# A change to a kernel

A Trainium2 kernel in raw Bass. Each change is traced through the code before it is run; then its result is given, and at the end why.

## The inputs

The reference program's inputs, by name, type and shape:

~~~text
L0_attn_x: float32 [16, 256, 128]
L0_attn_ln_g: float32 [128]
L0_attn_ln_b: float32 [128]
L0_attn_w_qkv: float32 [1024, 128]
L0_attn_w_out: float32 [128, 512]
L0_ffn_router_w: float32 [128, 8]
L0_ffn_router_b: float32 [8]
L0_ffn_sw1: float32 [128, 256]
L0_ffn_sb1: float32 [256]
L0_ffn_sw2: float32 [256, 128]
L0_ffn_sb2: float32 [128]
L0_ffn_rw1: float32 [8, 128, 256]
L0_ffn_rb1: float32 [8, 256]
L0_ffn_rw2: float32 [8, 256, 128]
L0_ffn_rb2: float32 [8, 128]
L1_attn_ln_w: float32 [128]
L1_attn_ln_b: float32 [128]
L1_attn_uv_w: float32 [640, 128]
L1_attn_uv_b: float32 [640]
L1_attn_gamma: float32 [2, 128]
L1_attn_beta: float32 [2, 128]
L1_attn_w: float32 [127]
L1_attn_o_w: float32 [128, 256]
L1_attn_o_b: float32 [128]
L1_ffn_gate_w: float32 [32, 128]
L1_ffn_gate_bias: float32 [32]
L1_ffn_expert_gate: float32 [32, 64, 128]
L1_ffn_expert_up: float32 [32, 64, 128]
L1_ffn_expert_down: float32 [32, 128, 64]
L1_ffn_shared_gate: float32 [128, 128]
L1_ffn_shared_up: float32 [128, 128]
L1_ffn_shared_down: float32 [128, 128]
~~~

## The kernel

This version passes the check below. Parts that the changes do not touch are left out, as marked.

~~~python
from contextlib import ExitStack
import numpy as np
import concourse.bass as bass
from concourse import mybir
F32 = mybir.dt.float32
F32R = mybir.dt.float32r
BF16 = mybir.dt.bfloat16
ALU = mybir.AluOpType
ACT = mybir.ActivationFunctionType
AX_X = mybir.AxisListType.X
P = 128
SEQS, SEQ, D = 16, 256, 128
G = 2
TOK = G * SEQ
TILES = TOK // P
STEPS = SEQS // G
HEADS, DH, WINDOW = 8, 64, 128
PAIRS = HEADS // 2
E0, HID0 = 8, 256
E1, HID1 = 32, 64
CH1 = E1 * HID1 // P
GROUPS = 4
GE = 256
RING = 4
EPS = 1e-5
MASKED = -3.0e38
TAKEN = -3.0e38
PAIR_SWAP = [i ^ 1 for i in range(32)]
C_LN0G, C_LN0B, C_B1, C_UVB, C_GAMMA, C_BETA, C_OB, C_LN1G, C_LN1B = 0, 1, 2, 20, 23, 25, 27, 28, 29
COLS = 30
OVERLAPS = [("qr2", "qa1"), ("qr3", "qa1"), ("kr2", "qs1"), ("kr3", "qs1"),
            ("qr1", "vrow0"), ("kr1", "vrow1"), ("rtmp1", "bs"), ("rtmp1", "orow"),
            ("pw0", "kb"), ("pw1", "kk0"), ("pw1", "kk1"),
            ("at", "sgl0"), ("at", "sgl1"), ("at", "sgl2"), ("at", "zr"), ("at", "ut0"), ("zr", "ut0"),
            ("atc", "uw0"), ("atc", "uw1"), ("atc", "uw2"), ("atc", "y0r"), ("atc", "ut1"), ("y0r", "ut1"),
            ("pt0", "hh0"), ("pt0", "hh1"), ("pt1", "hh2"), ("pt1", "lay"),
            ("pw0", "hid0"), ("pw0", "hid1"), ("pw1", "hid2"), ("pw1", "hid3"),
            ("kb", "hid0"), ("kb", "hid1"), ("kk0", "hid2"), ("kk0", "hid3"),
            ("kk1", "hid2"), ("kk1", "hid3"), ("z1c", "gt0")]
SHARED = {}
for a_, b_ in OVERLAPS:
    SHARED.setdefault(a_, []).append(b_)
    SHARED.setdefault(b_, []).append(a_)
class Line:
    def __init__(self, name, sem, unit, before, per_step):
        self.name, self.sem, self.unit = name, sem, unit
        self.before = before
        self.per_step = per_step
        self.base = 0
        self.count = 0
    def mark(self, instruction):
        instruction.then_inc(self.sem, self.unit)
        self.count += 1
        return (self, self.count)
def dry_counts():
    return {"before": {}, "per_step": {}, "free": {}, "made": {}}
def two_layers(nc, A, out, counts):
    pe, act, dve, pool, sp = nc.tensor, nc.scalar, nc.vector, nc.gpsimd, nc.sync
    ctx = ExitStack()
    with ctx:
        def sb(name, shape, dt=F32):
            return ctx.enter_context(nc.sbuf_tensor(name, shape, dt))
        def line(name, unit=1):
            n = Line(name, ctx.enter_context(nc.semaphore("s_" + name)), unit,
                     counts["before"].get(name, 1), counts["per_step"].get(name, 10))
            lines.append(n)
            return n
        lines = []
        PE, AC, DV, PL = line("pe"), line("act"), line("dve"), line("pool")
        XIN, WSC0, WSC1, OUT = line("x", 16), line("scratch0", 16), line("scratch1", 16), line("out", 16)
        WB = [line(f"wb{n}", 16) for n in range(RING)]
        STAGE = [Line(f"stage{n}", ctx.enter_context(nc.semaphore(f"s_stage{n}")), 16, 0, 0)
# ... lines 73 to 75 left out
        def load(name, shape, src=None, dt=F32):
            t = sb("w_" + name, shape, dt)
            resident[name] = (t, A[name] if src is None else src)
            return t
        xin = sb("xin", [P, TILES, D])
        cols = load("cols", [P, COLS])
        wqk = load("wqk", [P, HEADS * DH])
        wv = load("wv", [P, HEADS * DH])
# ... lines 84 to 92 left out
        vb = load("vb", [P, GE], A["vb"].partition_broadcast(P))
        rope1 = load("rope1", [P, 2, SEQ])
        wo1 = load("wo1", [P, 2, D])
        sd = load("sd", [P, P])
# ... lines 97 to 115 left out
        y0c, y1c = sb("y0c", [P, 2, TOK], F32R), sb("y1c", [P, 2, TOK], F32R)
        z0c, z1c = sb("z0c", [P, TOK]), sb("z1c", [P, TOK])
        lg0 = sb("lg0", [P, TILES, E0])
        mx0 = sb("mx0", [P, TILES])
        pr0 = sb("pr0", [P, TILES, E0])
        sm0 = sb("sm0", [P, TILES])
        gt0, eq0 = (z1c[:, h * SEQ:(h + 1) * SEQ].rearrange("p (t e f) -> p t e f", e=E0, f=E0)
                    for h in range(2))
        rk0 = sb("rk0", [P, TILES * E0])
# ... lines 125 to 131 left out
        kr = sb("kr", [P, PAIRS, TOK])
# ... lines 133 to 160 left out
        ut = [at[:, 3, :, :].rearrange("p h d -> p (h d)"), atc[:, 3, :]]
        qa1, qs1 = qr[:, 2:4, :], kr[:, 2:4, :]
        kb, kk = (pw[:, i, :, :].rearrange("p (g j) k -> p g j k", g=G) for i in range(2))
        vrow = [qk[:, 1, :].rearrange("p (b e) -> p b e", e=GE) for qk in (qr, kr)]
        bs = rtmp[:, 1, :]
        orow = rtmp[:, 1, :].rearrange("p (t d) -> p t d", d=D)
        gu = sb("gu", [P, 2, TOK])
# ... lines 168 to 170 left out
        ps = ctx.enter_context(nc.psum_tensor("ps", [P, 8, 512], F32))
        scratch0 = nc.dram_tensor("scratch0", (E0, TOK), F32).ap()
        scratch1 = nc.dram_tensor("scratch1", (E1, TOK), F32).ap()
        carriers = {e: ctx.enter_context(nc.semaphore(f"s_carrier{n}")) for n, e in enumerate((dve, sp))}
        def carry(eng):
            eng.sem_inc(carriers[eng], 1)
        step = [None]
        seen = {}
        free = {}
        made = {}
        def wait(eng, *marks):
            for ln, c in marks:
                if seen.get((eng, ln), -1 << 30) >= c:
                    continue
                seen[eng, ln] = c
                if step[0] is None:
                    eng.wait_ge(ln.sem, (ln.base + c) * ln.unit)
                else:
                    eng.wait_ge(ln.sem, step[0] * (ln.per_step * ln.unit) + (ln.before + c) * ln.unit)
                    if eng is sp:
                        carry(sp)
        def last_time(table, name):
            if step[0] is None:
                return []
            then = counts[table].get(name, {})
            return [(ln, then[ln.name] - ln.per_step) for ln in lines if ln.name in then]
        def wait_free(eng, *names):
            for n in [x for n in names for x in (n, *SHARED.get(n, ()))]:
                wait(eng, *(free[n] if n in free else last_time("free", n)))
        def wait_made(eng, *names):
            for n in names:
                wait(eng, *(made[n] if n in made else last_time("made", n)))
        def put(eng, instruction):
            return own[eng].mark(instruction)
        def so_far(eng):
            return (own[eng], own[eng].count)
        loaded, arrived = {}, set()
        for n, (name, (t, src)) in enumerate(resident.items()):
            s = ctx.enter_context(nc.semaphore("s_w_" + name))
            (sp, act)[n % 2].dma_start(t[tuple(slice(None) for _ in t.shape)], src).then_inc(s, 16)
            loaded[name] = s
            if n == 1:
                made["x"] = [XIN.mark(sp.dma_start(xin[:, :, :], A["x"][0]))]
        def need(eng, *names):
            for n in names:
                if (eng, n) not in arrived:
                    arrived.add((eng, n))
                    eng.wait_ge(loaded[n], 16)
        m = put(pool, pool.memset(ident[:, :], 0.0))
# ... lines 220 to 234 left out
        BANK = {f"b{i}": ps[:, i, :] for i in range(8)}
        def product(bank, lhs, rhs, start=True, stop=True):
            return pe.matmul(BANK[bank], lhs, rhs, start=start, stop=stop)
        def long_product(bank, high, low, cols_, start=True, stop=True):
            pe.matmul(BANK[bank], high, cols_[:, 0, :], start=start, stop=False)
            pe.matmul(BANK[bank], high, cols_[:, 1, :], start=False, stop=False)
            return pe.matmul(BANK[bank], low, cols_[:, 0, :], start=False, stop=stop)
        def split(parts, whole):
            high, low = parts
            m = put(pool, pool.tensor_copy(high, whole))
            wait(pool, m)
            return put(pool, pool.tensor_tensor(low, whole, high.bitcast(F32), ALU.subtract))
        def spread(ap, dims):
            return bass.AP(tensor=ap.tensor, offset=ap.offset, ap=[list(ap.ap[0])] + [list(d) for d in dims])
        def seqs(ap):
            return ap.rearrange("p (g t) -> p g t", g=G)
        def layer_norm(layer, src, dst, source, target):
# ... lines 252 to 258 left out
            wait(dve, m)
            m = put(dve, dve.tensor_scalar(ve[:, layer, :], mv[:, layer, :, 1], EPS, None, ALU.add))
            wait(pool, m)
            m = put(pool, pool.tensor_tensor(rstd[:, layer, :], ve[:, layer, :], half_power[:, :],
# ... lines 263 to 266 left out
            for t in range(TILES):
                m = put(dve, dve.tensor_scalar(dst[:, t, :], src[:, t, :], mv[:, layer, t, 0:1],
                                               rstd[:, layer, t:t + 1], ALU.subtract, ALU.mult))
            made[target] = [m]
            free.setdefault(source, []).append(m)
        def to_cols(bank, src, source, dst, target, affine=None):
            wait_made(pe, source)
            wait_free(pe, bank)
            for t in range(TILES):
                m = pe.transpose(BANK[bank][:, t * P:(t + 1) * P], src[:, t, :], ident[:, :])
            m = put(pe, m)
            free.setdefault(source, []).append(m)
            wait(act, m)
            wait_free(act, target)
            if affine is None:
                m = put(act, act.activation(dst[:, 0, :], BANK[bank], ACT.Copy))
                wait(dve, m)
                m = put(dve, dve.tensor_tensor(dst[:, 1, :], BANK[bank], dst[:, 0, :].bitcast(F32),
                                               ALU.subtract))
            else:
                need(act, "cols")
                g, b = affine
                m = put(act, act.activation(dst[:, :], BANK[bank], ACT.Identity,
                                            bias=cols[:, b:b + 1], scale=cols[:, g:g + 1]))
            free[bank] = [m]
            made[target] = [m]
        def to_rows(bank, bias):
            wait_made(act, "sum")
            wait_free(act, "lay")
            if bias is None:
                m = put(act, act.activation(lay[:, :], BANK["b7"], ACT.Copy))
            else:
                m = put(act, act.activation(lay[:, :], BANK["b7"], ACT.Identity, bias=bias, scale=1.0))
            free["b7"] = [m]
            yield
# ... lines 302 to 308 left out
        def rank_below_two(gt, eq, rk, value, n):
# ... lines 310 to 314 left out
            m = put(dve, dve.tensor_tensor(eq[:, :, :, :], eq[:, :, :, :],
                                           spread(tri[:, :, :], [(0, TILES), (E0, n), (1, n)]), ALU.mult))
            wait(dve, m)
            m = put(dve, dve.tensor_tensor(gt[:, :, :, :], gt[:, :, :, :], eq[:, :, :, :], ALU.add))
            wait(dve, m)
            m = put(dve, dve.tensor_reduce(rk[:, :], gt[:, :, :, :].rearrange("p t e f -> p (t e) f"),
                                           AX_X, ALU.add))
            wait(dve, m)
            return m
        def route0():
            need(pe, "rw0")
            wait_made(pe, "y0c")
            wait_free(pe, "b7")
# ... lines 328 to 332 left out
            m = put(pe, m)
            need(dve, "rb0", "tri")
            wait(dve, m)
            m = put(dve, dve.tensor_tensor(lg0[:, :, :], BANK["b7"][:, 0:TILES * E0].rearrange(
                "p (t e) -> p t e", e=E0), spread(rb0[:, :], [(0, TILES), (1, E0)]), ALU.add))
            free["b7"] = [m]
            wait(dve, m)
# ... lines 340 to 346 left out
            wait(dve, m)
            m = put(dve, dve.tensor_reduce(sm0[:, :], pr0[:, :, :], AX_X, ALU.add))
            wait(dve, m)
            m = put(dve, dve.reciprocal(mx0[:, :], sm0[:, :]))
            wait(dve, m)
            m = put(dve, dve.tensor_tensor(pr0[:, :, :], pr0[:, :, :],
                                           spread(mx0[:, :], [(1, TILES), (0, E0)]), ALU.mult))
            wait(dve, m)
            yield
# ... lines 356 to 358 left out
            m = put(dve, dve.scalar_tensor_tensor(
                out=wr0[:, :, :].rearrange("p t e -> p (t e)"), in0=rk0[:, :], scalar=2.0,
                in1=pr0[:, :, :].rearrange("p t e -> p (t e)"), op0=ALU.is_lt, op1=ALU.mult))
            yield
            wait(pe, m)
            wait_free(pe, "b7")
            for t in range(TILES):
                m = pe.transpose(BANK["b7"][0:E0, t * P:(t + 1) * P], wr0[:, t, :], ident[:, :])
            m = put(pe, m)
            free["wr0"] = [m]
            wait(act, m)
            wait_free(act, "wt0")
            m = put(act, act.activation(wt0[0:E0, :], BANK["b7"][0:E0, :], ACT.Copy))
            made["wt0"] = [m]
            free["b7"] = [m]
            wait(sp, m)
            wait_free(sp, "scratch0")
            w = WSC0.mark(sp.dma_start(scratch0, wt0[0:E0, :]))
            free["wt0"] = [w]
            wait(sp, w)
            free["scratch0"] = []
            for n in range(E0 // 2):
                wait_free(sp, f"wb{n}")
                src = bass.AP(tensor=scratch0.tensor, offset=2 * n * TOK,
                              ap=[[0, P], [TOK, 2], [1, TOK]])
                m = WB[n].mark(sp.dma_start(wb[:, 2 * n:2 * n + 2, :], src))
                free["scratch0"].append(m)
                made[f"wb{n}"] = [m]
        def project(p, bank):
            s = p % 2
            need(pe, "wqk")
            wait_made(pe, "z0c")
            wait_free(pe, bank)
            m = put(pe, product(bank, wqk[:, p * P:(p + 1) * P], z0c[:, :]))
            if p == PAIRS - 1:
                free["z0c"] = [m]
            wait(act, m)
            wait_free(act, f"qka{s}")
            m = put(act, act.activation(qka[:, s, :], BANK[bank], ACT.Copy))
            free[bank] = [m]
            yield
            wait(dve, m)
            wait_free(dve, f"qks{s}")
            carry(dve)
            sh = put(dve, dve.stream_shuffle(qks[:, s, :], qka[:, s, :], PAIR_SWAP))
            need(dve, "rope0")
            need(pool, "rope0")
            def table(i):
                return spread(rope0[:, i, :], [(0, G), (1, SEQ)])
            wait(pool, sh)
            wait_free(pool, f"kr{p}", f"qr{p}")
            t1 = put(pool, pool.tensor_tensor(seqs(kr[:, p, :]), seqs(qks[:, s, :]), table(1), ALU.mult))
            t2 = put(pool, pool.tensor_tensor(seqs(qr[:, p, :]), seqs(qks[:, s, :]), table(3), ALU.mult))
            wait_free(dve, f"rtmp{s}")
            c1 = put(dve, dve.tensor_tensor(seqs(rtmp[:, s, :]), seqs(qka[:, s, :]), table(0), ALU.mult))
            wait(dve, c1)
            c2 = put(dve, dve.tensor_tensor(seqs(qka[:, s, :]), seqs(qka[:, s, :]), table(2), ALU.mult))
            free[f"qks{s}"] = [t2]
            yield
            wait(dve, c2, t1)
            k_ = put(dve, dve.tensor_tensor(kr[:, p, :], kr[:, p, :], rtmp[:, s, :], ALU.add))
            wait(dve, t2)
            q_ = put(dve, dve.tensor_tensor(qr[:, p, :], qr[:, p, :], qka[:, s, :], ALU.add))
            free[f"rtmp{s}"], free[f"qka{s}"] = [k_], [q_]
            made[f"rope{p}"] = [q_]
        def values(t, bank):
            need(pe, "wv")
            wait_made(pe, "z0c")
            wait_free(pe, bank)
            m = put(pe, product(bank, z0c[:, t * P:(t + 1) * P], wv[:, :]))
            wait(act, m)
            wait_free(act, f"vr{t}")
            m = put(act, act.activation(vr[:, t, :, 0:DH], BANK[bank].rearrange(
                "p (h d) -> p h d", d=DH), ACT.Copy))
            free[bank] = [m]
            made[f"vr{t}"] = [m]
        units = [(g, p) for p in range(PAIRS) for g in range(G)]
        def scores(u):
            g, p = units[u]
            r = u % 2
            wait_free(pe, f"b{2 * r}", f"b{2 * r + 1}")
            for par in range(2):
                pe.matmul(ps[:, 2 * r + par, P:3 * P], short_ident[:, :],
                          mask[:, :, :].rearrange("p q k -> p (q k)"), start=True, stop=False,
                          skip_group_check=True)
            wait_made(pe, f"rope{p}")
            for qt in range(2):
                for par in range(2):
                    rows = slice(64 * par, 64 * par + 64)
                    q0 = g * SEQ + qt * P
                    m = pe.matmul(ps[:, 2 * r + par, qt * SEQ:(qt + 1) * SEQ], qr[rows, p, q0:q0 + P],
                                  kr[rows, p, g * SEQ:(g + 1) * SEQ], start=False, stop=True,
                                  skip_group_check=True)
            m = put(pe, m)
            if g == G - 1:
                free[f"qr{p}"] = free[f"kr{p}"] = [m]
            wait(dve, m)
            wait_free(dve, f"nmax{r}")
            m = put(dve, dve.tensor_reduce(
                nmax[:, r, :], ps[:, 2 * r:2 * r + 2, :].rearrange("p b (q k) -> p (b q) k", k=SEQ),
                AX_X, ALU.max, negate=True))
            wait(act, m)
            wait_free(act, f"pw{r}")
            for j in range(4):
                m = put(act, act.activation(
                    pw[:, r, j, :], ps[:, 2 * r + j // 2, (j % 2) * SEQ:(j % 2 + 1) * SEQ], ACT.Exp,
                    bias=nmax[:, r, j:j + 1], scale=1.0))
            free[f"b{2 * r}"] = free[f"b{2 * r + 1}"] = [m]
            free[f"nmax{r}"] = [m]
            made[f"pw{r}"] = [m]
        def turn(u):
            r = u % 2
            wait_made(pe, f"pw{r}")
            made[f"pt{r}"] = []
            for par in range(2):
                bank = f"b{4 + par}"
                wait_free(pe, bank)
                for j in range(4):
                    qt, kt = j // 2, j % 2
                    m = pe.transpose(BANK[bank][:, j * P:(j + 1) * P],
                                     pw[:, r, 2 * par + qt, kt * P:(kt + 1) * P], ident[:, :])
                m = put(pe, m)
                free[f"pw{r}"] = [m]
                dst = pt[:, r, 4 * par:4 * par + 4, :].rearrange("p a q -> p (a q)")
                eng = act if par or u % 2 else dve
                wait(eng, m)
                wait_free(eng, f"pt{r}")
                if eng is act:
                    m = put(act, act.activation(dst, BANK[bank], ACT.Copy))
                else:
                    m = put(dve, dve.tensor_copy(dst, BANK[bank]))
                free[bank] = [m]
                made[f"pt{r}"].append(m)
        def weigh(u):
            g, p = units[u]
            r = u % 2
            wait_made(pe, f"pt{r}", f"vr{2 * g}", f"vr{2 * g + 1}")
            wait_free(pe, "b6")
            for j in range(4):
                par, qt = j // 2, j % 2
                for kt in range(2):
                    m = pe.matmul(BANK["b6"][:, j * (DH + 1):(j + 1) * (DH + 1)],
                                  pt[:, r, 4 * par + 2 * qt + kt, :],
                                  vr[:, 2 * g + kt, 2 * p + par, :], start=kt == 0, stop=kt == 1)
            m = put(pe, m)
            free[f"pt{r}"] = [m]
            free[f"vr{2 * g}"] = free[f"vr{2 * g + 1}"] = [m]
            o = BANK["b6"][:, 0:4 * (DH + 1)].rearrange("p (j d) -> p j d", d=DH + 1)
            wait(dve, m)
            m = put(dve, dve.reciprocal(rden[:, :], o[:, :, DH]))
            wait(dve, m)
            if u == 0:
                wait_free(dve, "at")
            dst = at[:, 2 * g:2 * g + 2, 2 * p:2 * p + 2, :].rearrange("p q h d -> p h q d")
            m = put(dve, dve.tensor_tensor(
                dst, o[:, :, 0:DH].rearrange("p (h q) d -> p h q d", q=2),
                spread(rden[:, :], [(2, 2), (1, 2), (0, DH)]), ALU.mult))
            free["b6"] = [m]
            made["at"] = [m]
        def attention_cols(c):
            bank = f"b{4 + c % 2}"
            wait_made(pe, "at")
            wait_free(pe, bank)
            for t in range(TILES):
                m = pe.transpose(BANK[bank][:, t * P:(t + 1) * P],
                                 at[:, t, 2 * c:2 * c + 2, :].rearrange("p h d -> p (h d)"), ident[:, :])
            m = put(pe, m)
            free["at"] = [m]
            if c == 0:
                wait_free(act, "atc")
                wait_free(dve, "atc")
            if c % 2:
                wait(act, m)
                m = put(act, act.activation(atc[:, c, :], BANK[bank], ACT.Copy))
            else:
                wait(dve, m)
                m = put(dve, dve.tensor_copy(atc[:, c, :], BANK[bank]))
            free[bank] = [m]
            made[f"atc{c}"] = [m]
        def up0(e):
            for c in range(2):
                i = 2 * e + c
                k = (2 * ((e + 1) % (E0 + 1)) + c) % 4
                bank = f"b{k}"
                wait_made(pe, "y0c", "w1")
                wait_free(pe, bank)
                m = put(pe, long_product(bank, w1[:, 0, e, c * P:(c + 1) * P],
                                         w1[:, 1, e, c * P:(c + 1) * P], y0c))
                if e == E0 - 1:
                    free["y0c"] = [m]
                wait(act, m)
                wait_free(act, f"hid{k}")
                m = put(act, act.activation(hid[:, k, :], BANK[bank], ACT.Gelu,
                                            bias=cols[:, C_B1 + i:C_B1 + i + 1], scale=1.0))
                free[bank] = [m]
                if e < E0:
                    eng = pool if c else dve
                    wait(eng, m)
                    wait_made(eng, f"wb{e // 2}")
                    m = put(eng, eng.tensor_tensor(hid[:, k, :], hid[:, k, :], wb[:, e, :], ALU.mult))
                    if e % 2:
                        free[f"wb{e // 2}"] = [m] if c == 0 else [*free[f"wb{e // 2}"], m]
                made[f"hid{k}"] = [m]
        def down0(e):
            for c in range(2):
                k = (2 * ((e + 1) % (E0 + 1)) + c) % 4
                need(pe, "w2")
                wait_made(pe, f"hid{k}")
                if e == E0 and c == 0:
                    wait_free(pe, "b7")
                m = put(pe, product("b7", w2[:, e, c, :], hid[:, k, :], start=e == E0 and c == 0,
                                    stop=e == E0 - 1 and c == 1))
                free[f"hid{k}"] = [m]
            made["sum"] = [m]
        def layer0(side, late=lambda e: None):
            n = len(units)
            early = [route0(), project(2, "b7"), project(3, "b7")]
            for i in range(n):
                scores(i)
                if i == 0:
                    for t in range(TILES):
                        values(t, f"b{4 + t}")
                if i >= 1:
                    turn(i - 1)
                if i >= 2:
                    weigh(i - 2)
                for gen, at_ in ((1, (1, 1, 2)), (2, (3, 3, 4)), (0, (2, 3, 5, 6))):
                    for _ in range(at_.count(i)):
                        next(early[gen], None)
                if i == n - 1:
                    side()
            for gen in early:
                for _ in gen:
                    pass
            side()
            turn(n - 1)
            weigh(n - 2)
            up0(E0)
            weigh(n - 1)
            up0(0)
            side()
            attention_cols(0)
            attention_cols(1)
            down0(E0)
            attention_cols(2)
            attention_cols(3)
            side()
            up0(1)
            need(pe, "wo0", "b2")
            for c in range(4):
                wait_made(pe, f"atc{c}")
                m = product("b7", wo0[:, c, :], atc[:, c, :], start=False, stop=False)
            free["atc"] = [put(pe, m)]
            wait_made(pe, "wt0")
            free["wt0"].append(put(pe, product("b7", b2[:, :], wt0[:, :], start=False, stop=False)))
            for e in range(E0):
                down0(e)
                if e + 2 < E0:
                    up0(e + 2)
                side()
                late(e)
        def route1():
            need(pe, "gw")
            wait_made(pe, "y1c")
            wait_free(pe, "b7")
            n = TILES * E1
            for t in range(TILES):
                for part in range(2):
                    m = pe.matmul(BANK["b7"][:, t * E1:(t + 1) * E1],
                                  y1c[:, part, t * P:(t + 1) * P].bitcast(F32), gw[:, :],
                                  start=part == 0, stop=part == 1)
            m = put(pe, m)
            wait(act, m)
            m = put(act, act.activation(er1[:, :], BANK["b7"][:, 0:n], ACT.Exp, scale=-1.0))
            free["b7"] = [m]
            yield
            yield
            need(dve, "gb", "tri")
            wait(dve, m)
            m = put(dve, dve.tensor_scalar(er1[:, :], er1[:, :], 1.0, None, ALU.add))
            wait(dve, m)
            m = put(dve, dve.reciprocal(sc1[:, :, :].rearrange("p t e -> p (t e)"), er1[:, :]))
            wait(dve, m)
            m = put(dve, dve.tensor_tensor(ch1[:, :, :], sc1[:, :, :],
                                           spread(gb[:, :], [(0, TILES), (1, E1)]), ALU.add))
            wait(dve, m)
            flat = ch1[:, :, :].rearrange("p t (g e) -> p (t g) e", g=GROUPS)
            carry(dve)
            for i in range(TILES * GROUPS):
                m = put(dve, dve.max(top[:, i, :], flat[:, i, :]))
            wait(dve, m)
            m = put(dve, dve.tensor_tensor(gs1[:, :, :].rearrange("p t g -> p (t g)"),
                                           top[:, :, 0], top[:, :, 1], ALU.add))
            wait(dve, m)
            yield
            rank_below_two(gt1, eq1, rk1, gs1[:, :, :], GROUPS)
            m = put(dve, dve.tensor_scalar(gm1[:, :], rk1[:, :], 2.0, None, ALU.is_lt))
            wait(dve, m)
            mk = mk1[:, :, :].rearrange("p t (g e) -> p (t g) e", g=GROUPS)
            m = put(dve, dve.tensor_tensor(mk, flat, spread(gm1[:, :], [(1, TILES * GROUPS),
                                                                        (0, E1 // GROUPS)]), ALU.mult))
            wait(dve, m)
            m = put(dve, dve.tensor_scalar(mk1[:, :, :], mk1[:, :, :], 0.0, None, ALU.add))
            wait(dve, m)
            yield
# ... lines 664 to 672 left out
            wait(dve, m)
            m = put(dve, dve.tensor_tensor(mr1[:, :, :], mr1[:, :, :], sc1[:, :, :], ALU.mult))
            wait(dve, m)
            m = put(dve, dve.tensor_reduce(sm1[:, :], mr1[:, :, :], AX_X, ALU.add))
            wait(dve, m)
            m = put(dve, dve.tensor_scalar(sm1[:, :], sm1[:, :], 1e-20, None, ALU.add))
            wait(dve, m)
            m = put(dve, dve.reciprocal(sm1[:, :], sm1[:, :]))
            wait(dve, m)
            wait_free(dve, "wr1")
            m = put(dve, dve.scalar_tensor_tensor(
                out=wr1[:, :, :], in0=mr1[:, :, :], scalar=2.5,
                in1=spread(sm1[:, :], [(1, TILES), (0, E1)]), op0=ALU.mult, op1=ALU.mult))
            yield
            yield
            wait(pe, m)
            wait_free(pe, "b6")
            for t in range(TILES):
                m = pe.transpose(BANK["b6"][0:E1, t * P:(t + 1) * P], wr1[:, t, :], ident[:, :])
            m = put(pe, m)
            free["wr1"] = [m]
            wait(act, m)
            wait_free(act, "wt1")
            m = put(act, act.activation(wt1[:, :], BANK["b6"][0:E1, :], ACT.Copy))
            free["b6"] = [m]
            wait(sp, m)
            wait_free(sp, "scratch1")
            free["scratch1"] = []
            w = WSC1.mark(sp.dma_start(scratch1, wt1[:, :]))
            free["wt1"] = [w]
            made["scratch1"] = [w]
        def spread_weights(n):
            k = n % RING
            wait_made(sp, "scratch1")
            wait_free(sp, f"wb{k}")
            for par in range(2):
                src = bass.AP(tensor=scratch1.tensor, offset=(4 * n + par) * TOK,
                              ap=[[0, 64], [2 * TOK, 2], [1, TOK]])
                m = WB[k].mark(sp.dma_start(wb[64 * par:64 * par + 64, 2 * k:2 * k + 2, :], src))
            free["scratch1"].append(m)
            made[f"wb{k}"] = [m]
        def gated_unit():
            need(pe, "uvw")
            need(act, "cols")
            wait_made(pe, "z1c")
            for c, dst in ((2, bs[:, :]), (0, ut[0]), (1, ut[1])):
                bank = f"b{(4, 5, 6)[c]}"
                wait_free(pe, bank)
                m = put(pe, product(bank, uvw[:, c * P:(c + 1) * P], z1c[:, :]))
                wait(act, m)
                wait_free(act, "bs" if c == 2 else f"ut{c}")
                m = put(act, act.activation(dst, BANK[bank], ACT.Silu,
                                            bias=cols[:, C_UVB + c:C_UVB + c + 1], scale=1.0))
                free[bank] = [m]
                if c == 2:
                    bs_ready = m
                    yield
            u_ready = m
            yield
            need(dve, "cols", "rope1")
            need(pool, "rope1")
            def table(i):
                return spread(rope1[:, i, :], [(0, G), (1, SEQ)])
            wait(dve, bs_ready)
            wait_free(dve, "qa1", "qs1")
            for i in range(2):
                m = put(dve, dve.tensor_scalar(qa1[:, i, :], bs[:, :], cols[:, C_GAMMA + i:C_GAMMA + i + 1],
                                               cols[:, C_BETA + i:C_BETA + i + 1], ALU.mult, ALU.add))
            free["bs"] = [m]
            wait(dve, m)
            turned = []
            for i in range(2):
                carry(dve)
                m = put(dve, dve.stream_shuffle(qs1[:, i, :], qa1[:, i, :], PAIR_SWAP))
                wait(pool, m)
                turned.append(put(pool, pool.tensor_tensor(seqs(qs1[:, i, :]), seqs(qs1[:, i, :]),
                                                           table(1), ALU.mult)))
            yield
            for h in range(2):
                bank = f"b{4 + h}"
                wait_free(pe, bank)
                for t in range(2):
                    tt = 2 * h + t
                    m = pe.matmul(BANK[bank][:, t * GE:(t + 1) * GE], z1c[:, tt * P:(tt + 1) * P],
                                  uvw[:, 3 * P:5 * P], start=True, stop=True)
                m = put(pe, m)
                need(dve, "vb")
                wait(dve, m)
                wait_free(dve, f"vrow{h}")
                v = vrow[h][:, :, :]
                m = put(dve, dve.tensor_tensor(v, BANK[bank].rearrange("p (t e) -> p t e", e=GE),
                                               spread(vb[:, :], [(0, 2), (1, GE)]), ALU.add))
                free[bank] = [m]
                wait(act, m)
                v_ready = put(act, act.activation(v, v, ACT.Silu))
            free["z1c"] = [so_far(pe)]
            yield
            for i in range(2):
                m = put(dve, dve.tensor_tensor(seqs(qa1[:, i, :]), seqs(qa1[:, i, :]), table(0), ALU.mult))
            wait(dve, m)
            for i in range(2):
                wait(dve, turned[i])
                m = put(dve, dve.tensor_tensor(qa1[:, i, :], qa1[:, i, :], qs1[:, i, :], ALU.add))
            free["qs1"] = [m]
            yield
            wait(pe, m)
            need(dve, "relb")
            kk_ready = []
            r = relb[:, :, :]
            flipped = bass.AP(tensor=r.tensor, offset=r.offset + SEQ - 1,
                              ap=[list(r.ap[0]), [SEQ, 2], [-1, SEQ]])
            for g in range(G):
                bank = f"b{4 + g}"
                wait_free(pe, bank)
                for jb in range(2):
                    j0 = g * SEQ + jb * P
                    m = pe.matmul(BANK[bank][:, jb * SEQ:(jb + 1) * SEQ], qa1[:, 1, j0:j0 + P],
                                  qa1[:, 0, g * SEQ:(g + 1) * SEQ], start=True, stop=True)
                m = put(pe, m)
                free["qa1"] = [m]
                wait(dve, m)
                wait_free(dve, "kb")
                m = put(dve, dve.scalar_tensor_tensor(
                    out=kb[:, g, :, :], in0=BANK[bank].rearrange("p (j i) -> p j i", i=SEQ),
                    scalar=float(D) ** -0.5, in1=flipped, op0=ALU.mult, op1=ALU.add))
                free[bank] = [m]
                wait(dve, m)
                wait_free(dve, f"kk{g}")
                kk_ready.append(put(dve, dve.scalar_tensor_tensor(
                    out=kk[:, g, :, :], in0=kb[:, g, :, :], scalar=0.0, in1=kb[:, g, :, :],
                    op0=ALU.max, op1=ALU.mult)))
            free["kb"] = [kk_ready[1]]
            yield
            for g in range(G):
                bank = f"b{4 + g}"
                wait(pe, kk_ready[g], v_ready)
                wait_free(pe, bank)
                for ec in range(2):
                    for jb in range(2):
                        m = pe.matmul(BANK[bank][:, ec * SEQ:(ec + 1) * SEQ],
                                      vrow[g][:, jb, ec * P:(ec + 1) * P], kk[:, g, jb, :],
                                      start=jb == 0, stop=jb == 1)
                m = put(pe, m)
                free[f"kk{g}"] = free[f"vrow{g}"] = [m]
                wait(dve, m, u_ready)
                wait_free(dve, "gu")
                for ec in range(2):
                    m = put(dve, dve.tensor_tensor(
                        gu[:, ec, g * SEQ:(g + 1) * SEQ], BANK[bank][:, ec * SEQ:(ec + 1) * SEQ],
                        ut[ec][:, g * SEQ:(g + 1) * SEQ], ALU.mult))
                free[bank] = [m]
            free["ut0"] = free["ut1"] = made["gu"] = [m]
        def up1(c):
            r = (c + 1) % 3
            bg, bu = f"b{2 * ((c + 1) % 2)}", f"b{2 * ((c + 1) % 2) + 1}"
            wait_made(pe, "y1c", "sgu", "eg", "eu")
            wg, wu = [[sgu[:, part, n, :] if c < 0 else w[:, part, c, :] for part in range(2)]
                      for n, w in enumerate((eg, eu))]
            wait_free(pe, bg)
            m = put(pe, long_product(bg, *wg, y1c))
            wait(act, m)
            wait_free(act, f"sgl{r}")
            s = put(act, act.activation(sgl[:, r, :], BANK[bg], ACT.Silu))
            free[bg] = [s]
            wait_free(pe, bu)
            m = put(pe, long_product(bu, *wu, y1c))
            if c == CH1 - 1:
                free["y1c"] = [m]
            wait(dve, m)
            if c < 0:
                wait(dve, s)
                wait_free(dve, f"hh{r}")
                m = put(dve, dve.tensor_tensor(hh[:, r, :], BANK[bu], sgl[:, r, :], ALU.mult))
                free[bu], free[f"sgl{r}"] = [m], [m]
            else:
                k = c // 2 % RING
                wait_made(dve, f"wb{k}")
                wait_free(dve, f"uw{r}")
                m = put(dve, dve.tensor_tensor(uw[:, r, :], BANK[bu], wb[:, c % (2 * RING), :], ALU.mult))
                free[bu] = [m]
                if c % 2:
                    free[f"wb{k}"] = [m]
                    if c // 2 + RING < CH1 // 2:
                        spread_weights(c // 2 + RING)
                wait(pool, m, s)
                wait_free(pool, f"hh{r}")
                m = put(pool, pool.tensor_tensor(hh[:, r, :], uw[:, r, :], sgl[:, r, :], ALU.mult))
                free[f"uw{r}"] = free[f"sgl{r}"] = [m]
            made[f"hh{r}"] = [m]
        def down1(c):
            r = (c + 1) % 3
            need(pe, "ed", "sd")
            wait_made(pe, f"hh{r}")
            w = sd[:, :] if c < 0 else ed[:, c, :]
            if c < 0:
                wait_free(pe, "b7")
            m = put(pe, product("b7", w, hh[:, r, :], start=c < 0, stop=c == CH1 - 1))
            free[f"hh{r}"] = [m]
            made["sum"] = [m]
        def experts1(side, first_side=lambda: None):
            up1(-1)
            first_side()
            up1(0)
            down1(-1)
            need(pe, "wo1")
            wait_made(pe, "gu")
            for ec in range(2):
                m = product("b7", wo1[:, ec, :], gu[:, ec, :], start=False, stop=False)
            free["gu"] = [put(pe, m)]
            up1(1)
            for c in range(CH1):
                down1(c)
                if c + 2 < CH1:
                    up1(c + 2)
                side()
        def split_layer1():
            pieces = [("sgu", A["sgu"], [sgu[:, part, :, :] for part in range(2)])]
            for name, w in (("eg", eg), ("eu", eu)):
                pieces += [(name, A[name][:, c:c + 4, :], [w[:, part, c:c + 4, :] for part in range(2)])
                           for c in range(0, CH1, 4)]
            def staged(n):
                return gu[:, n % 2, :].rearrange("p (c k) -> p c k", k=P)[:, 0:pieces[n][1].shape[1], :]
            def fetch(n):
                wait_free(sp, f"staged{n % 2}")
                made[f"staged{n % 2}"] = [STAGE[n % 2].mark(sp.dma_start(staged(n), pieces[n][1]))]
            for n in range(2):
                fetch(n)
            for n, (name, _, parts) in enumerate(pieces):
                yield
                wait_made(pool, f"staged{n % 2}")
                m = split(parts, staged(n))
                free[f"staged{n % 2}"] = free["gu"] = made[name] = [m]
                if n + 2 < len(pieces):
                    fetch(n + 2)
        def end_layer0(next_index):
            yield from to_rows("b5", None)
            wait_made(dve, "sum rows", "x")
            wait_free(dve, "x1")
            m = put(dve, dve.tensor_tensor(x1[:, :, :], xin[:, :, :],
                                           BANK["b5"].rearrange("p (t d) -> p t d", d=D), ALU.add))
            free["b5"] = made["x1"] = [m]
            free.pop("x1", None)
            wait(sp, m)
            made["x"] = [XIN.mark(sp.dma_start(xin[:, :, :], A["x"][next_index]))]
            free.pop("x", None)
        def norm1():
            yield from layer_norm(1, x1, y1r, "x1", "y1r")
            yield
            yield from layer_norm(1, y1r, zr, "y1r", "zr")
            yield
            to_cols("b6", zr, "zr", z1c, "z1c", (C_LN1G, C_LN1B))
        def norm0():
            yield from layer_norm(0, xin, y0r, "x", "y0r")
            yield
            yield from layer_norm(0, y0r, zr, "y0r", "zr")
            to_cols("b6", y0r, "y0r", y0c, "y0c")
            yield
            to_cols("b5", zr, "zr", z0c, "z0c", (C_LN0G, C_LN0B))
        def end_layer1_input():
            to_cols("b5", y1r, "y1r", y1c, "y1c")
        def shortcut():
            wait_made(pool, "y1r")
            wait_free(pool, "x1s")
            m = put(pool, pool.tensor_tensor(x1s[:, :, :], x1[:, :, :], y1r[:, :, :], ALU.add))
            made["x1s"] = [m]
            free["y1r"].append(m)
            free["x1"].append(m)
        def end_layer1(index):
            yield from to_rows("b4", cols[:, C_OB:C_OB + 1])
            wait_made(dve, "sum rows", "x1s")
            wait_free(dve, "orow")
            m = put(dve, dve.tensor_tensor(orow[:, :, :], x1s[:, :, :],
                                           BANK["b4"].rearrange("p (t d) -> p t d", d=D), ALU.add))
            free["b4"] = free["x1s"] = [m]
            wait(sp, m)
            free["orow"] = [OUT.mark(sp.dma_start(out[index], orow[:, :, :]))]
        def run_all(*steps):
            for gen in steps:
                for _ in gen:
                    pass
        def abreast(first, lead, second):
            for n in range(1 << 10):
                a = next(first, "done")
                b = next(second, "done") if n >= lead else None
                if a == b == "done":
                    return
                yield
        def steps_of(*steps):
            for gen in steps:
                yield from gen
        wait(pe, pool_ready)
        wait(dve, pool_ready)
        run_all(norm0(), project(0, "b5"), project(1, "b6"))
        need(pool, "w1")
        m = split([w1[:, part, :, :] for part in range(2)], w1_whole)
        made["w1"] = free["wb0"] = free["wb1"] = free["wb2"] = [m]
# ... lines 969 to 974 left out
        before = {ln.name: ln.count for ln in lines}
# ... lines 976 to 982 left out
        def all_wait(total):
            for eng in (pe, act, dve, pool, sp):
                for ln in lines:
                    eng.wait_ge(ln.sem, total(ln) * ln.unit)
            seen.clear()
            free.clear()
            made.clear()
# ... lines 990 to 992 left out
        with nc.Fori(1, STEPS) as register:
# ... lines 994 to 998 left out
            next(finish0)
            side = steps_of(abreast(norm1(), 1, norm0()), abreast(gated_unit(), 1, project(0, "b6")),
                            project(1, "b5"))
            experts1(lambda: next(side, None), lambda: run_all(finish0))
            finish1 = end_layer1(register - 1)
            next(finish1)
            run_all(side)
            end_layer1_input()
            run_all(finish1)
# ... lines 1008 to 1010 left out
        def table(marks_of):
            return {n: {ln.name: max(c for l2, c in marks if l2 is ln) for ln, _ in marks}
                    for n, marks in marks_of.items()}
# ... lines 1014 to 1024 left out
def shape_constants():
# ... lines 1026 to 1042 left out
    ang = (freq[:, None] * tok.astype(f4)[None, :]).astype(f4).astype(np.float64)
    rope1 = np.zeros((P, 2, SEQ), f4)
    rope1[:, 0] = np.repeat(np.cos(ang), 2, axis=0)
    s = np.repeat(np.sin(ang), 2, axis=0)
    s[0::2] *= -1.0
    rope1[:, 1] = s
    tri = np.tril(np.ones((E0, E0), f4), -1)
    return {"rope0": rope0, "rope1": rope1, "tri": tri}
def lay_out(i):
    def t(a):
        return np.asarray(a)
# ... lines 1054 to 1059 left out
    b1 = np.concatenate([t(i["L0_ffn_rb1"]), t(i["L0_ffn_sb1"])[None]]).reshape(2 * (E0 + 1), P)
    cols = np.stack([t(i["L0_attn_ln_g"]), t(i["L0_attn_ln_b"]), *b1,
                     uvb[0:P], uvb[P:2 * P], pair(uvb[2 * GE:]),
                     pair(t(i["L1_attn_gamma"])[0]), pair(t(i["L1_attn_gamma"])[1]),
# ... lines 1064 to 1068 left out
    return {
        "x": rows(i["L0_attn_x"]),
        "cols": cols,
        "wqk": wqk,
        "wv": wqkv[HEADS * DH:].T,
# ... lines 1074 to 1093 left out
def kernel(**inputs):
# ... lines 1095 to 1097 left out
    def build(counts):
        nc = bacc.Bacc("TRN2", target_bir_lowering=False, num_devices=1)
        A = {n: nc.dram_tensor("in_" + n, a.shape, mybir.dt.from_np(a.dtype), kind="ExternalInput").ap()
             for n, a in arrays.items()}
        out = nc.dram_tensor("out", (STEPS, P, TILES, D), F32, kind="ExternalOutput").ap()
        return nc, two_layers(nc, A, out, counts)
# ... lines 1104 to 1110 left out
~~~

## The check

Each version is built for the chip and then run in the instruction-level simulator with its race detector on. The run must end, and the outputs must be finite and agree with the reference within bounds. A version can fail by a data race, a semaphore race, a deadlock, NaN or inf, wrong values, a read of memory that it has not written, or a refusal by the build. The simulator fills memory that was never written with NaN and refuses most reads of bytes that still belong to an earlier tile.

## Change 1, to the kernel above

~~~diff
--- before.py
+++ after.py
@@ -409,6 +409,7 @@
             wait_free(pool, f"kr{p}", f"qr{p}")
             t1 = put(pool, pool.tensor_tensor(seqs(kr[:, p, :]), seqs(qks[:, s, :]), table(1), ALU.mult))
             t2 = put(pool, pool.tensor_tensor(seqs(qr[:, p, :]), seqs(qks[:, s, :]), table(3), ALU.mult))
+            yield
             wait_free(dve, f"rtmp{s}")
             c1 = put(dve, dve.tensor_tensor(seqs(rtmp[:, s, :]), seqs(qka[:, s, :]), table(0), ALU.mult))
             wait(dve, c1)
@@ -582,7 +583,9 @@
                     turn(i - 1)
                 if i >= 2:
                     weigh(i - 2)
-                for gen, at_ in ((1, (1, 1, 2)), (2, (3, 3, 4)), (0, (2, 3, 5, 6))):
+                if i >= 4 and i % 2 == 0:
+                    attention_cols(i // 2 - 2)
+                for gen, at_ in ((1, (1, 1, 2, 2)), (2, (3, 3, 4, 4)), (0, (2, 3, 5, 6))):
                     for _ in range(at_.count(i)):
                         next(early[gen], None)
                 if i == n - 1:
@@ -597,10 +600,8 @@
             weigh(n - 1)
             up0(0)
             side()
-            attention_cols(0)
-            attention_cols(1)
+            attention_cols(2)
             down0(E0)
-            attention_cols(2)
             attention_cols(3)
             side()
             up0(1)
@@ -726,28 +727,32 @@
                 free[bank] = [m]
                 if c == 2:
                     bs_ready = m
-                    yield
+                yield
             u_ready = m
-            yield
-            need(dve, "cols", "rope1")
+            need(dve, "rope1")
             need(pool, "rope1")
             def table(i):
                 return spread(rope1[:, i, :], [(0, G), (1, SEQ)])
-            wait(dve, bs_ready)
-            wait_free(dve, "qa1", "qs1")
+            wait(act, bs_ready)
+            wait_free(act, "qa1")
+            affine = []
             for i in range(2):
-                m = put(dve, dve.tensor_scalar(qa1[:, i, :], bs[:, :], cols[:, C_GAMMA + i:C_GAMMA + i + 1],
-                                               cols[:, C_BETA + i:C_BETA + i + 1], ALU.mult, ALU.add))
-            free["bs"] = [m]
-            wait(dve, m)
+                affine.append(put(act, act.activation(
+                    qa1[:, i, :], bs[:, :], ACT.Identity, bias=cols[:, C_BETA + i:C_BETA + i + 1],
+                    scale=cols[:, C_GAMMA + i:C_GAMMA + i + 1])))
+            free["bs"] = [affine[1]]
+            yield
             turned = []
             for i in range(2):
+                wait(dve, affine[i])
+                if i == 0:
+                    wait_free(dve, "qs1")
                 carry(dve)
                 m = put(dve, dve.stream_shuffle(qs1[:, i, :], qa1[:, i, :], PAIR_SWAP))
                 wait(pool, m)
                 turned.append(put(pool, pool.tensor_tensor(seqs(qs1[:, i, :]), seqs(qs1[:, i, :]),
                                                            table(1), ALU.mult)))
-            yield
+                yield
             for h in range(2):
                 bank = f"b{4 + h}"
                 wait_free(pe, bank)
@@ -765,16 +770,16 @@
                 free[bank] = [m]
                 wait(act, m)
                 v_ready = put(act, act.activation(v, v, ACT.Silu))
-            free["z1c"] = [so_far(pe)]
-            yield
+                if h == 1:
+                    free["z1c"] = [so_far(pe)]
+                yield
             for i in range(2):
                 m = put(dve, dve.tensor_tensor(seqs(qa1[:, i, :]), seqs(qa1[:, i, :]), table(0), ALU.mult))
-            wait(dve, m)
-            for i in range(2):
-                wait(dve, turned[i])
+                wait(dve, m, turned[i])
                 m = put(dve, dve.tensor_tensor(qa1[:, i, :], qa1[:, i, :], qs1[:, i, :], ALU.add))
-            free["qs1"] = [m]
-            yield
+                if i == 1:
+                    free["qs1"] = [m]
+                yield
             wait(pe, m)
             need(dve, "relb")
             kk_ready = []
@@ -801,8 +806,9 @@
                 kk_ready.append(put(dve, dve.scalar_tensor_tensor(
                     out=kk[:, g, :, :], in0=kb[:, g, :, :], scalar=0.0, in1=kb[:, g, :, :],
                     op0=ALU.max, op1=ALU.mult)))
-            free["kb"] = [kk_ready[1]]
-            yield
+                if g == 1:
+                    free["kb"] = [kk_ready[1]]
+                yield
             for g in range(G):
                 bank = f"b{4 + g}"
                 wait(pe, kk_ready[g], v_ready)
@@ -821,6 +827,8 @@
                         gu[:, ec, g * SEQ:(g + 1) * SEQ], BANK[bank][:, ec * SEQ:(ec + 1) * SEQ],
                         ut[ec][:, g * SEQ:(g + 1) * SEQ], ALU.mult))
                 free[bank] = [m]
+                if g == 0:
+                    yield
             free["ut0"] = free["ut1"] = made["gu"] = [m]
         def up1(c):
             r = (c + 1) % 3
@@ -881,6 +889,7 @@
             free["gu"] = [put(pe, m)]
             up1(1)
             for c in range(CH1):
+                side()
                 down1(c)
                 if c + 2 < CH1:
                     up1(c + 2)
~~~

### Trace

1. Hunks in the diff's order.
   - `project`: a `yield` between t2 and c1. Touches qks, kr, qr, rtmp, qka.
   - `layer0` loop: `attention_cols(i // 2 - 2)` at i = 4 and 6; `project(2)` and `project(3)` get four `next` calls each. Touches at, atc, b4, b5, b7.
   - `layer0` tail: columns 0 and 1 leave; column 2 now precedes `down0(E0)`.
   - `gated_unit`: a yield per c; the affine on qa1 moves from DVE to ACT; more yields; `free["z1c"]`, `free["qs1"]` and `free["kb"]` are set under an index test.
   - `experts1`: a second `side()` per c, ahead of `down1(c)`.

2. `project` segments. There are now three yields, hence four segments: A (matmul, qka), B (shuffle, t1, t2), C (c1, c2), D (the two adds). Calls `(1, 1, 2, 2)` run A and B at i=1, C and D at i=2. Calls `(3, 3, 4, 4)` run A and B at i=3, C and D at i=4. With `units` ordered by p, then g, pair 2 is scored at i=4,5 and pair 3 at i=6,7. So `made["rope2"]` exists from i=2 and `made["rope3"]` from i=4, both before `wait_made(pe, f"rope{p}")`. Had one call been missing, the wait would have fallen back to `last_time`; the four entries prevent that.

3. Does the pause leave a slot unguarded? `free["qks0"]` is set in C and `free["qka0"]` in D. Another project with the same s would have to start in between. Project(2) has s=0 and project(3) s=1, and project(2) is finished at i=2. In the side stream project(0) ends inside its `abreast` and project(1) follows it. t1 and t2 are generator locals, and D still does `wait(dve, c2, t1)` and `wait(dve, t2)`. No gap appears.

4. Bank b7 in `early`: i=2 runs project(2) C and D, then route0's first segment; i=3 runs project(3) A and B, then route0's second. Project frees b7 in A by `free[bank] = [m]`. Some route0 lines are left out, but its calls `(2, 3, 5, 6)` are unchanged, and project still takes b7 only in A, at i=1 and i=3 as before.

5. Early `attention_cols`. At i=4, `turn(3)` and `weigh(2)` precede column 0, which reads `at[:, t, 0:2, :]`, that is p=0, written by weigh(0) and weigh(1). `made["at"]` then holds weigh(2)'s DVE mark, a later count on the same line, and ScalarE and VectorE queues are strict FIFO by the Trainium skill's PSUM page. At i=6 column 1 reads heads 2 and 3, written by weigh(2) and weigh(3); weigh(4) is the newest mark. Column 2 comes after weigh(7) and reads heads 4 and 5. Column 3 reads heads 6 and 7. Every reader has its writers behind it.

6. Can a later weigh overwrite bytes being transposed? weigh(3) at i=5 writes heads 2 and 3, weigh(4) heads 4 and 5; column 0 reads heads 0 and 1. The slices are disjoint. `free["at"]` ends as column 3's PE mark, which covers the earlier transposes.

7. Banks b4 and b5 there. Column 0 uses b4, just after turn(3); `wait_free(pe, bank)` takes turn(3)'s copy mark. DVE copies and sets `free["b4"]`, and turn(4) at i=5 waits for it. Column 1 uses b5 with ACT in the same way. The Trainium skill's PSUM page makes two engines in one bank and quadrant a hardware error; here each handover of the bank carries a semaphore.

8. Is atc free so early? It shares bytes with uw0–2, y0r and ut1. Column 0 does `wait_free(act, "atc")` and `wait_free(dve, "atc")`, which expand through `SHARED`. In the loop none of these names has been refreshed by that point if layer0 leads the body (lines 994 to 998 are left out), so each resolves to the previous iteration's last marks. `free["y0r"]` collects both readers: the second normalisation and `to_cols`. `free["ut1"]` comes from the gu product. Column 1's ACT write comes after column 0's ACT waits. Within layer0 the first `side()` comes at i=7, so no side work in layer0 precedes column 0 or 1. The declarations on lines 133 to 160 are left out; the printed overlaps name no further tenant of atc. The reader, the wo0 product, still waits on each `atc{c}`.

9. `gated_unit`, first part. c runs 2, 0, 1 on b6, b4, b5. At n=0 it writes bs through b6; at n=1 project(0) takes b6 after `wait_free(pe, "b6")`, which finds `free["b6"]` from bs's ACT read. `u_ready = m` is taken after the third yield, and m is a local still holding c=1's ACT mark, which covers c=0 as well.

10. The affine on ACT. `wait(act, bs_ready)` orders the same-engine read after write. `wait_free(act, "qa1")` expands to qr2 and qr3, so ACT waits for the scores that last read those bytes; `free["qa1"]` is a PE mark that follows every DVE use of qa1. Bias and scale are `[P, 1]` columns, a form `to_cols` also uses, and the skill's ScalarE page gives func(scale·in + bias), so gamma stays the factor and beta the addend. `need(act, "cols")` stands at the top. DVE loses `need(dve, "cols")`; the printed DVE code has no other reader of cols.

11. DVE and Pool after it. DVE does `wait(dve, affine[i])` before shuffling qa1[i], and `wait_free(dve, "qs1")` at i=0 covers kr2 and kr3. Pool waits for each shuffle before turning qs1[i] in place. Does the in-place DVE multiply of qa1[1] overtake ACT? DVE has waited for affine[1] by then. The add waits `wait(dve, m, turned[i])`, so both its operands are ready. PE's `wait(pe, m)` holds i=1's add, covering i=0.

12. The conditional frees. `free["z1c"] = [so_far(pe)]` at h=1 follows all the z1c products. `free["qs1"]` at i=1 and `free["kb"]` at g=1 carry the same marks as before. kb, kk and vrow waits are unchanged. In the g=0 tail, `free["b4"]` is set before the yield, and ut0, ut1 and gu are published only after g=1.

13. `bs` lies on `rtmp[:, 1, :]` together with orow, a pair absent from `OVERLAPS`. Is that newly exposed? bs waits for rtmp1, last written by project(3), which itself waited for orow's DMA. The new orow is written in `run_all(finish1)`, after `run_all(side)`, and waits for project(1)'s rtmp1 mark. That transitive chain still stands.

14. `experts1` now calls `side()` 32 times. `next(side, None)` tolerates exhaustion. Could gu be overwritten before its read? The wo1 product and `free["gu"]` precede the loop, and `wait_free(dve, "gu")` uses that mark. The b7 sum is untouched, because the side stream uses b4, b5 and b6. xin and x1 come from finish0, drained by `first_side()`. Project(1) on qr1 and kr1 follows gated_unit and waits for vrow0, vrow1 and bs.

15. Deadlock and counts. Every new wait names a mark issued earlier in emission order or in the previous iteration, so in-order queues leave no cycle. Marks per step change, but `before` and `per_step` come from counted lines, not from constants.

16. Weighing. No fault was followed to a failure. The riskiest new access is the write of atc at i=4 over bytes shared with uw, y0r and ut1; column 0's two `wait_free(..., "atc")` lines close it. Next is ACT's write of qa1, closed by `wait_free(act, "qa1")`. The remaining doubt lies in unseen aliases and loop lines. The forecast is a pass.

Verdict before the run: it passes the check (chance of passing: 90 in 100).

### Result

The version passed the check.

## Why change 1 passed

A near version failed with a data race:

~~~text
RaceCondition: Single-core race (core 0)
READ(kr) without proper synchronization with prior op WRITE(kr) which is Pool instruction #23, but this READ is only synchronized with Pool instructions through #20.
Prior Instruction I-257 :  PL TensorTensor wait:S[s_dve]>=41 out=[dt.float32@kr_set+1024:[[2048, 128], [1, 512]]] in=[dt.float32@qks_set:[[1024, 128], [1, 512]], dt.float32@w_rope0_set+256:[[1024, 128], [0, 2], [1, 256]]] op=AluOpType.mult  update:S[s_pool]++1
[cut]
~~~

From that version to this one:

~~~diff
--- before.py
+++ after.py
@@ -586,5 +586,5 @@
                 if i >= 4 and i % 2 == 0:
                     attention_cols(i // 2 - 2)
-                for gen, at_ in ((1, (1, 1, 2)), (2, (3, 3, 4)), (0, (2, 3, 5, 6))):
+                for gen, at_ in ((1, (1, 1, 2, 2)), (2, (3, 3, 4, 4)), (0, (2, 3, 5, 6))):
                     for _ in range(at_.count(i)):
                         next(early[gen], None)
~~~

The easiest break was the extra `yield` in `project`. It makes four segments, and only the last one issues `k_` and `q_` and sets `made[f"rope{p}"] = [q_]`. The kernel before the change had two yields, so `(1, 1, 2)` and `(3, 3, 4)` ran all three segments.

The near version kept those calls with four segments. Pair 2's last segment was then left for the drain `for gen in early:`, after `scores(4)` had been issued. `wait_made(pe, "rope2")` found no mark. With `step[0]` None, `last_time` returns `[]`, so no wait was emitted. That the race arises in such a first pass is likely; the call itself is left out.

The message names the Pool write at `kr_set+1024`. At 512 elements a pair this is pair 2, multiplied by rope0 table 1: t1. The reader is cut off; likely it is the `scores(4)` matmul, ordered with Pool only through #20 when t1 is #23.

`(1, 1, 2, 2)` and `(3, 3, 4, 4)` run the last segment at i=2 and i=4, before the scores at i=4 and i=6. The rule comes from the code: `wait_made` orders a reader after a write of the same pass only by a mark published before that `wait_made` is emitted.

The trace in hindsight. The forecast was right. Step 2 decided it: it counted four segments against four calls and said that with one call missing the wait "would have fallen back to `last_time`", which the near version confirms.

Step 4 rested in part on route0's left-out lines, step 8 on the left-out declarations and loop start. The pass settles, for the simulator, the doubts about early `atc` writes, ACT's write of `qa1`, and the b4 and b5 handovers. It does not settle them for the chip; no chip run is shown.

To carry over. When a `yield` is added to a generator advanced by fixed `next` counts, recount its segments, and check that the segment publishing its `made` mark runs before the first reader's `wait_made` is emitted.
